# A change to a kernel

A Trainium2 kernel in raw Bass. Each change is traced through the code before it is run; then its result is given, and at the end why.

## The inputs

The reference program's inputs, by name, type and shape:

~~~text
L0_attn_x: float32 [4, 1024, 128]
L0_attn_W1: float32 [128, 256]
L0_attn_b1: float32 [256]
L0_attn_W2: float32 [128, 256]
L0_attn_b2: float32 [256]
L0_attn_conv_w: float32 [256, 4]
L0_attn_conv_b: float32 [256]
L0_attn_A_log: float32 [256, 16]
L0_attn_x_proj_w: float32 [256, 96]
L0_attn_dt_proj_w: float32 [64, 256]
L0_attn_dt_proj_b: float32 [256]
L0_attn_D_skip: float32 [256]
L0_attn_Wo: float32 [256, 128]
L0_attn_bo: float32 [128]
L0_ffn_router_w: float32 [8, 128]
L0_ffn_gate_w: float32 [8, 352, 128]
L0_ffn_up_w: float32 [8, 352, 128]
L0_ffn_down_w: float32 [8, 128, 352]
L0_c: float32 [4, 128]
L0_wmod: float32 [128, 768]
~~~

## The kernel

This version passes the check below. Parts that the changes do not touch are left out, as marked.

~~~python
from contextlib import ExitStack
import concourse.bass as bass
from concourse import mybir
fp32 = mybir.dt.float32
int32 = mybir.dt.int32
ALU = mybir.AluOpType
ACT = mybir.ActivationFunctionType
AX = mybir.AxisListType
ds = bass.ds
P = 128
BATCH, SEQ, HID = 4, 1024, 128
MLP, NSTATE, DTRANK, CONVK = 256, 16, 64, 4
EXPERTS, INTER, TOPK = 8, 352, 2
NTOK = BATCH * SEQ
HALVES = MLP // P
BANK = 512
CH = SEQ // P
SEG = SEQ // BANK
SEGS = NTOK // BANK
CS = BANK // P
STEPS = SEGS * NSTATE
# ... lines 22 to 24 left out
RING, S_SLOTS, DBU_BANKS, DA_SLOTS, C_GROUP, LAG = 6, 3, 3, 6, 4, 3
INNER = [(c * P, min(P, INTER - c * P)) for c in range(-(-INTER // P))]
NIN = len(INNER)
XS_SLOTS = 4
SHARED = BATCH - 1
def tiles_for(rows):
    return rows * TOPK * SEQ // P + EXPERTS - 1
SHARED_TILES, LAST_TILES = -(-tiles_for(SHARED) // XS_SLOTS) * XS_SLOTS, tiles_for(1)
TILES = SHARED_TILES + LAST_TILES
# ... lines 34 to 39 stand in the diff
        eng.wait_ge(signal, count)
def pool_chunks(k):
    s = k // NSTATE
    return 1 + k % 2 if s < 2 else k % 2 if s == SEGS - 1 else 1
def act_scaled(k):
    return sum(CS - pool_chunks(j) for j in range(k + 1))
def pool_scaled(k):
    return sum(pool_chunks(j) > 0 for j in range(k + 1))
# ... lines 48 to 53 stand in the diff
            return ctx.enter_context(nc.sbuf_tensor(name, shape, dt))
        def sem(name):
            return ctx.enter_context(nc.semaphore(name))
        xT = sb("xT", [P, NTOK])
        ident = sb("ident", [P, P])
# ... lines 59 to 65 stand in the diff
        w2 = sb("w2", [P, MLP])
        wo = sb("wo", [P, HALVES, HID])
        xproj = sb("xproj", [P, HALVES, PROJ])
        dtw = sb("dtw", [DTRANK, MLP])
# ... lines 70 to 80 left out
        cT = sb("cT", [P, BATCH])
        siluc = sb("siluc", [P, BATCH])
        mod = sb("mod", [P, 6, BATCH])
        modt = sb("modt", [P, 2, BATCH])
        gabo = sb("gabo", [P, BATCH])
        gahalf = sb("gahalf", [P, BATCH])
# ... lines 87 to 97 stand in the diff
        sq = [sb(f"sq{k}", [P, BANK]) for k in range(2)]
        hT = [sb(f"hT{k}", [P, HALO + BANK]) for k in range(2)]
        small = sb("small", [P, 2, 3, CS])
        u = sb("u", [P, 2, HALVES, BANK])
        gate = sb("gate", [P, 3, HALVES, BANK])
# ... lines 103 to 108 left out
        delta = sb("delta", [P, 2, HALVES, BANK])
        S = sb("S", [P, S_SLOTS, CS, MLP])
        dA = sb("dA", [P, DA_SLOTS, BANK])
        Cb = sb("Cb", [P, 2, C_GROUP, BANK])
        ring = sb("ring", [P, RING, HALVES, BANK])
# ... lines 114 to 120 stand in the diff
        stat = sb("stat", [P, 3, CS])
        prob = sb("prob", [P, SW])
        ahead = sb("ahead", [P, SW * EXPERTS])
        chosen = sb("chosen", [P, TOPK, RW])
        both = sb("both", [P, RW + RW + EXPERTS])
        ntile = sb("ntile", [P, EXPERTS])
        firsts = sb("firsts", [P, EXPERTS])
        starts = sb("starts", [P, EXPERTS])
        ends = sb("ends", [P, EXPERTS])
# ... lines 130 to 141 stand in the diff
        expert = sb("expert", [P, TILES], int32)
        ring_all = ring[:, :, :, :].rearrange("p r a t -> p (r a t)")
        wmod = ring_all[:, 0:6 * P].rearrange("p (k m) -> p k m", k=6)
        w1 = ring_all[:, 2 * BANK:2 * BANK + MLP]
        convb = ring_all[:, 4 * BANK:4 * BANK + MLP * CONVK]
        down_w = soft[:, :, :, :].rearrange("p k a t -> p (k a t)").rearrange("p (c m) -> p c m", c=NIN)
        experts_w = gateup_w[:, 0:EXPERTS * 2 * INTER].rearrange("p (e k i) -> p e k i", e=EXPERTS, k=2)
        GATH_SLOTS = 16
        gath = ring_all[:, 0:GATH_SLOTS * TOPK * HID].rearrange("p (q j h) -> p q j h", j=TOPK, h=HID)
        mix = ring_all[:, GATH_SLOTS * TOPK * HID:GATH_SLOTS * TOPK * HID + CH * HID].rearrange("p (c h) -> p c h", h=HID)
# ... lines 152 to 158 stand in the diff
        both_w = tiles_of(s_all, 4 * NIN * P, 2, INTER + NIN * P)
        psum = ctx.enter_context(nc.psum_tensor("psum", [P, 8 * BANK], fp32))
        def bank(i, n=1):
            return psum[:, i * BANK:(i + n) * BANK]
        PY = bank(0, 2)
        PYc = PY.rearrange("p (c m) -> p c m", c=CS)
        FB, FA, FT = bank(5), bank(6), bank(7)
# ... lines 166 to 168 left out
        PX, PM = bank(6)[:, 0:P], bank(7)
# ... lines 170 to 175 left out
        PIECES = ["fmean", "fvar", "frstd", "u0", "u1", "gate0", "gate1", "uT0", "uT1",
                  "xproj", "bt", "dt0", "dt1", "dT0", "dT1",
                  "yT0", "yT1", "wo", "tmean", "tvar", "trstd", "logit", "rows", "prefix"]
        filled = {n: sem(f"{n}_filled") for n in PIECES}
        read = {n: sem(f"{n}_read") for n in PIECES}
        loaded = {n: sem(f"load_{n}") for n in ("c", "attn", "gateup", "down")}
        loaded_x = [sem(f"loaded_x{b}") for b in range(BATCH)]
        zeroed = sem("zeroed")
        setup = sem("setup")
        siluc_ready, mod_filled, mod_step, a_exp, corr_ready, corr_filled, const_ready = (
            sem(n) for n in ("siluc_ready", "mod_filled", "mod_step", "a_exp", "corr_ready", "corr_filled", "const_ready"))
        sq_ready, lnv_ready, y0_ready, newton, halo_ready, h_ready = (
            [sem(f"{n}{k}") for k in range(2)] for n in ("sq_ready", "lnv_ready", "y0_ready", "newton", "halo_ready", "h_ready"))
        tanh_u, u_ready, gabo_added = sem("tanh_u"), sem("u_ready"), sem("gabo_added")
        av_ready, e_ready, lw_ready, w_ready, softplus_step, delta_ready = (
            sem(n) for n in ("av_ready", "e_ready", "lw_ready", "w_ready", "softplus_step", "delta_ready"))
        c_stored, c_loaded = sem("c_stored"), [sem(f"c_loaded{k}") for k in range(2)]
# ... lines 193 to 214 stand in the diff
        MOD_STEPS = 23
        CONSTS = 7
        PLACE_STEPS = 4
# ... lines 218 to 221 left out
        def writes(b):
            return 16 * b * TOPK * CS
# ... lines 224 to 228 left out
        SHARED_SEGS = SHARED * SEG
# ... lines 230 to 232 left out
        def tile_schedule(eng, tile, beside, combine):
            for t in range(MIX_STEP + BATCH * CH + 4):
# ... lines 235 to 237 left out
                if t < TILES + 2:
                    rnd = min(t // XS_SLOTS, (TILES - 1) // XS_SLOTS)
# ... lines 240 to 243 left out
        def _(sp):
            sp.dma_start(cT[:, :], cT_d).then_inc(loaded["c"], 16)
            sp.dma_start(wmod, wmod_d.rearrange("h (k m) -> h k m", k=6)).then_inc(loaded["c"], 16)
            sp.dma_start(bo[:, :], bo_d).then_inc(loaded["c"], 16)
            sp.dma_start(xT[:, 0:SEQ], xT_d[:, 0:SEQ]).then_inc(loaded_x[0], 16)
            sp.dma_start(w1, w1_d).then_inc(loaded["attn"], 16)
            sp.dma_start(convb, conv_d.rearrange("d k -> (d k)").partition_broadcast(P)).then_inc(loaded["attn"], 16)
            sp.dma_start(conv[:, :, :], conv_d.rearrange("(a p) m -> p a m", p=P)).then_inc(loaded["attn"], 16)
            sp.dma_start(cols[:, :, :], cols_d.rearrange("p (k a) -> p k a", k=5)).then_inc(loaded["attn"], 16)
            sp.dma_start(A[:, :, :], alog_d.rearrange("(a p) m -> p a m", p=P)).then_inc(loaded["attn"], 16)
            sp.dma_start(w2[:, :], w2_d).then_inc(loaded["attn"], 16)
            sp.dma_start(xproj[:, :, :], xproj_d.rearrange("(a p) m -> p a m", p=P)).then_inc(loaded["attn"], 16)
            sp.dma_start(dtw[:, :], dtw_d).then_inc(loaded["attn"], 16)
            sp.dma_start(wo[:, :, :], wo_d.rearrange("(a p) m -> p a m", p=P)).then_inc(loaded["attn"], 16)
            sp.dma_start(router[:, :], router_d).then_inc(loaded["attn"], 16)
            for b in range(1, BATCH):
                sp.dma_start(xT[:, b * SEQ:(b + 1) * SEQ], xT_d[:, b * SEQ:(b + 1) * SEQ]).then_inc(loaded_x[b], 16)
            def store_rows(f):
                sp.wait_ge(read["xproj"], f + 1)
                sp.dma_start(c_rows[f * NSTATE:(f + 1) * NSTATE, :], xp[DTRANK + NSTATE:PROJ, :]).then_inc(c_stored, 16)
            def load_rows(group_):
                first = group_ * C_GROUP
                sp.wait_ge(c_stored, 16 * (first // NSTATE + 1))
                wait(sp, prod_ready, first - C_GROUP)
                sp.dma_start(Cb[:, group_ % 2, :, :].rearrange("p n t -> p (n t)"),
                             c_rows[first:first + C_GROUP, :].rearrange("n t -> (n t)").partition_broadcast(P)
                             ).then_inc(c_loaded[group_ % 2], 16)
            store_rows(0)
# ... lines 272 to 284 stand in the diff
                clear(i)
            for s in range(SEGS):
                if s + 1 < SEGS:
# ... lines 288 to 295 left out
                if s == SEGS - 1:
                    sp.wait_ge(delta_ready, SEGS * HALVES)
# ... lines 298 to 306 left out
                            clear(early + (group_ - 2) * 3 + i)
            sp.wait_ge(read["dT1"], SEGS)
            sp.wait_ge(table_cleared, 16 * CLEARS)
# ... lines 310 to 351 stand in the diff
            nc.gpsimd.memset(ones[:, :], 1.0).then_inc(setup, 1)
# ... lines 353 to 360 stand in the diff
                                    pattern=[[1, P]], channel_multiplier=-1).then_inc(setup, 1)
            nc.gpsimd.affine_select(out=before[:, :, :], in_=before[:, :, :], compare_op=ALU.is_gt, fill=0.0, base=0,
                                    pattern=[[1, EXPERTS], [-1, EXPERTS]], channel_multiplier=0).then_inc(setup, 1)
            nc.gpsimd.affine_select(out=late[:, :], in_=late[:, :], compare_op=ALU.is_gt, fill=0.0, base=HALO,
# ... lines 365 to 376 stand in the diff
                if front is not None and gap == 17:
                    pool.wait_ge(read["fmean"], front + 1)
                    nc.gpsimd.tensor_scalar(xT[:, cut(front)], xT[:, cut(front)], gabo[:, front // SEG:front // SEG + 1], None,
                                            ALU.add).then_inc(gabo_added, 1)
# ... lines 381 to 386 stand in the diff
                s, n = divmod(k, NSTATE)
                own = pool_chunks(k)
                if own:
                    if n == 0:
                        pool.wait_ge(read["bt"], s + 1)
                        pool.wait_ge(read["dT1"], s + 1)
                    wait(pool, turned_in, HALVES * (k - S_SLOTS + 1))
# ... lines 394 to 396 left out
            pool.wait_ge(mod_step, MOD_STEPS)
# ... lines 398 to 402 left out
            for k in range(STEPS):
# ... lines 404 to 407 left out
                if s % SEG == 0:
                    nc.gpsimd.tensor_copy(state[:, n, :], ring[:, k % RING, :, BANK - 1]).then_inc(kept, 1)
                    pool.wait_ge(kept, s // SEG * NSTATE + n + 1)
                group_, own = divmod(k, C_GROUP)
                pool.wait_ge(c_loaded[group_ % 2], 16 * (group_ // 2 + 1))
                nc.gpsimd.tensor_tensor(ring[:, k % RING], ring[:, k % RING],
                                        Cb[:, group_ % 2, own, :].unsqueeze(1).to_broadcast([P, HALVES, BANK]),
# ... lines 415 to 443 stand in the diff
                return nc.tensor.matmul(out, lhsT, rhs, start=start, stop=stop)
            def turn(out, block_in, start=True):
                return nc.tensor.matmul(out, block_in, ident[0:block_in.shape[0], 0:block_in.shape[0]],
                                        is_transpose=True, start=start, stop=True, skip_group_check=True)
            last_read = {"FA": None, "FB": None, "FT": None}
# ... lines 449 to 561 left out
            def prefix(call):
# ... lines 563 to 565 left out
                def work(out):
                    product(out[:, 0:width], below[:, :], both[:, RW:RW + width], True, False)
                    for j in range(1, chunks + 1):
                        at = RW - j * EXPERTS
# ... lines 570 to 572 left out
            def gap_work(gap, window):
                front_, inner_, tail_ = places(gap, window)
                call = routed(window)
# ... lines 576 to 646 left out
            def gate_up(k, par):
                pe.wait_ge(xt_read, k + 1)
                pe.wait_ge(weights_copied, k + 1)
                wait(pe, silu_ready, k - 1)
# ... lines 651 to 653 left out
                wait(pe, inner_ready, k - 1)
                if k == 1:
                    pe.wait_ge(y_out, SEGS)
# ... lines 657 to 659 left out
            def down(k, par, e):
# ... lines 661 to 663 left out
                wait(pe, o_read, k - 1)
# ... lines 665 to 667 left out
                last.then_inc(o_filled, 1)
            def combine(m):
                h, rest = divmod(m, CH // SEG)
                if rest == 0 and 1 <= h <= BATCH * SEG:
                    h -= 1
                    wait(pe, mt_read, h)
                    pe.wait_ge(mixed, (h + 1) * (CH // SEG * TOPK))
# ... lines 675 to 677 left out
            def tile(k, par, rnd):
                if k == SHARED_TILES:
                    pe.wait_ge(table, 3)
                if k + 1 < TILES:
                    slot = (par + 1) % XS_SLOTS
# ... lines 683 to 695 stand in the diff
            def square(name, f, k):
                act.wait_ge(read[name], f + 1)
                nc.scalar.activation(sq[k][:, :], xc[k][:, :], ACT.Square).then_inc(sq_ready[k], 1)
# ... lines 699 to 704 left out
            def modulate(name, f, k):
                b = f // SEG
                act.wait_ge(read[name], f + 1)
                nc.scalar.activation(hT[k][:, HALO:HALO + BANK], xc[k][:, :], ACT.Identity, scale=mod[:, 3 * k + 1, b:b + 1],
                                     bias=mod[:, 3 * k, b:b + 1]).then_inc(h_ready[k], 1)
            def front(gap, f):
# ... lines 711 to 716 left out
                if gap == 25:
                    wait(act, filled["gate1"], f)
                    old = zeros[:, 0:HALO] if f % SEG == 0 else hT[0][:, BANK:HALO + BANK]
                    nc.scalar.copy(hT[0][:, 0:HALO], old).then_inc(halo_ready[0], 1)
                    act.wait_ge(halo_ready[0], f + 1)
                    modulate("frstd", f, 0)
                if gap in (30, 3):
                    a = int(gap == 3)
                    act.wait_ge(filled[f"u{a}"], f + 1)
                    nc.scalar.activation(u[:, f % 2, a, :], FA, ACT.Tanh, scale=0.5, bias=zhalf[:, a:a + 1]
                                         ).then_inc(read[f"u{a}"], 1)
                if gap == 4:
                    act.wait_ge(read["u1"], f + 1)
# ... lines 730 to 737 left out
            def project(gap, f):
# ... lines 739 to 746 left out
                if gap in (13, 15):
                    a = (gap - 13) // 2
                    act.wait_ge(filled[f"dt{a}"], f + 1)
                    wait(act, delta_ready, f * HALVES)
                    nc.scalar.activation(ev[:, a, :], FB, ACT.Abs, bias=cols[:, 3, a:a + 1]).then_inc(av_ready, 1)
                    nc.scalar.activation(rv[:, a, :], FB, ACT.Relu, bias=cols[:, 3, a:a + 1]).then_inc(read[f"dt{a}"], 1)
# ... lines 753 to 759 left out
                if gap in (18, 21):
                    a = (gap - 18) // 3
                    act.wait_ge(read["dt1"], f + 1)
                    wait(act, delta_ready, f * HALVES + a)
                    nc.scalar.activation(FB, ev[:, a, :], ACT.Identity, bias=1.0).then_inc(w_ready, 1)
            def tail(gap, f):
                if gap == 6:
                    act.wait_ge(summed, NSTATE * HALVES * (f + 1))
                    nc.scalar.copy(ysb[:, :, :].rearrange("p c m -> p (c m)"), PY).then_inc(y_out, 1)
# ... lines 769 to 775 left out
            def routing(gap, f):
                if gap == 0:
                    act.wait_ge(route, f * ROUTE_STEPS + 2)
                    nc.scalar.activation(FT[:, 2 * SW:3 * SW], FT[:, SW:2 * SW], ACT.Exp).then_inc(prob_exp, 1)
                if gap == 6:
# ... lines 781 to 787 stand in the diff
                    routing(gap, window - 2)
                if tail_ is not None:
                    tail(gap, tail_)
# ... lines 791 to 794 left out
            def scale_in(k):
                s, n = divmod(k, NSTATE)
                if n == 0:
                    act.wait_ge(read["bt"], s + 1)
                    act.wait_ge(read["dT1"], s + 1)
                wait(act, turned_in, HALVES * (k - S_SLOTS + 1))
# ... lines 801 to 803 left out
            def decay(k, a):
# ... lines 805 to 807 left out
                wait(act, scanned, k * HALVES + a - DA_SLOTS + 1)
                nc.scalar.activation(dA[:, (k * HALVES + a) % DA_SLOTS, :], delta[:, s % 2, a, :], ACT.Exp,
                                     scale=A[:, a, n:n + 1]).then_inc(da_ready, 1)
            act.wait_ge(loaded["c"], 48)
            nc.scalar.activation(siluc[:, :], cT[:, :], ACT.Silu).then_inc(siluc_ready, 1)
            act.wait_ge(loaded["attn"], 16 * ATTN_LOADS)
# ... lines 814 to 820 stand in the diff
            for k in (0, 1):
                scale_in(k)
                for a in range(HALVES):
                    decay(k, a)
            for k in range(STEPS):
# ... lines 826 to 837 left out
            act.wait_ge(turned_in, STEPS * HALVES)
            act.wait_ge(loaded["gateup"], 32)
            act.wait_ge(group, GROUP_STEPS)
            def copy_weights(k, par):
                if k == SHARED_TILES:
                    act.wait_ge(table, 3)
                wait(act, u_filled, k - 1)
                e = act.value_load(expert[0:1, ds(k, 1)], min_val=0, max_val=EXPERTS - 1)
                nc.scalar.copy(both_w[:, par % 2, :], gateup_w[:, ds(e * 2 * INTER, INTER + NIN * P)]).then_inc(weights_copied, 1)
            copy_weights(0, 0)
            def tile(k, par, rnd):
                if k + 1 < TILES:
                    copy_weights(k + 1, par + 1)
                if k < TILES:
                    act.wait_ge(g_filled, k + 1)
                    wait(act, inner_ready, k - 1)
                    nc.scalar.activation(silu[:, par % 2, :], PG(par)[:, 0:NIN * P], ACT.Silu).then_inc(silu_ready, 1)
            def combine(m):
                h, rest = divmod(m - 3, CH // SEG)
# ... lines 857 to 863 left out
        def _(dve):
# ... lines 865 to 950 left out
            def routing(gap, f):
# ... lines 952 to 973 left out
                if gap == 4:
                    at = g * SW if b == BATCH - 1 else 0
# ... lines 976 to 991 left out
            def tile_places(total, most, then):
                over = past[:, 0:EXPERTS * most].rearrange("p (e k) -> p e k", e=EXPERTS)
                shape = [P, EXPERTS, most]
# ... lines 995 to 1001 left out
            def positions(call):
# ... lines 1003 to 1006 left out
                cut_ = slice(g * CS, g * CS + chunks)
                s = [call * PLACE_STEPS]
                def then(ins):
                    ins.then_inc(place, 1)
                    s[0] = s[0] + 1
                    dve.wait_ge(place, s[0])
                total = FT[:, width:width + EXPERTS]
                slot = FT[:, 2 * RW:2 * RW + width]
                picked = FT[:, 4 * RW:4 * RW + TOPK * width].rearrange("p (j w) -> p j w", j=TOPK)
                found = FT[:, 6 * RW:6 * RW + TOPK * chunks].rearrange("p (j c) -> p j c", j=TOPK)
                dve.wait_ge(filled["prefix"], call + 1)
# ... lines 1018 to 1021 left out
                then(V.tensor_tensor(by_expert(slot), by_expert(FT[:, 0:width]),
                                     starts[:, :].unsqueeze(1).to_broadcast([P, chunks, EXPERTS]), ALU.add))
                if not last:
                    then(V.tensor_tensor(starts[:, :], starts[:, :], total, ALU.add))
                then(V.tensor_tensor(picked, chosen[:, :, 0:width], slot.unsqueeze(1).to_broadcast([P, TOPK, width]), ALU.mult))
# ... lines 1027 to 1038 stand in the diff
                V.tensor_tensor(pt, tile_f[:, 0:n].unsqueeze(2).to_broadcast(shape),
                                ends[:, :].unsqueeze(1).to_broadcast(shape), ALU.is_ge).then_inc(signal, 1)
                dve.wait_ge(signal, count + 1)
                V.reduce_sum(expert_f[:, 0:n], pt, AX.X).then_inc(signal, 1)
                dve.wait_ge(signal, count + 2)
                V.scalar_tensor_tensor(expert[:, first:first + n], expert_f[:, 0:n], float(EXPERTS - 1), zeros[:, 0:n],
# ... lines 1045 to 1051 stand in the diff
                    ins.then_inc(group, 1)
                    s[0] += 1
                    if more:
# ... lines 1055 to 1063 stand in the diff
                if gap == 10:
                    shape = [P, EXPERTS, SHARED * CH]
                    then(V.tensor_tensor(over, free[:, :].unsqueeze(2).to_broadcast(shape),
                                         tile_128[:, 0:SHARED * CH].unsqueeze(1).to_broadcast(shape), ALU.is_gt), True)
                    then(V.reduce_sum(ntile[:, :], over, AX.X))
# ... lines 1069 to 1076 left out
                if gap == 14:
                    shape = [P, SHARED_TILES, EXPERTS]
# ... lines 1079 to 1082 left out
                if gap == 16:
                    then(V.scalar_tensor_tensor(expert[:, 0:SHARED_TILES], expert_f[:, :], float(EXPERTS - 1),
                                                zeros[:, 0:SHARED_TILES], ALU.min, ALU.add))
                if gap == 17:
                    then(V.tensor_tensor(pt, pt, free[:, :].unsqueeze(1).to_broadcast([P, SHARED_TILES, EXPERTS]), ALU.mult))
                if gap == 18:
# ... lines 1089 to 1103 stand in the diff
                call = routed(window)
                if 0 <= window - 2 < SEGS:
# ... lines 1106 to 1112 stand in the diff
                if inner_ is not None:
                    project(gap, inner_)
                if front_ is not None:
                    front(gap, front_)
            def scan(k, a):
                s, n = divmod(k, NSTATE)
                if a == 0:
                    wait(dve, summed, HALVES * (k - RING + 1))
                    if s % SEG:
                        dve.wait_ge(kept, s // SEG * NSTATE + n + 1)
                dve.wait_ge(turned_in, k * HALVES + a + 1)
                dve.wait_ge(da_ready, k * HALVES + a + 1)
                V.tensor_tensor_scan(ring[:, k % RING, a, :], dA[:, (k * HALVES + a) % DA_SLOTS, :], db(k, a),
                                     state[:, n, a:a + 1] if s % SEG else 0.0, ALU.mult, ALU.add).then_inc(scanned, 1)
            V.memset(mean_w[:, :], 1.0 / HID).then_inc(mod_step, 1)
            V.memset(eps[:, :], LN_EPS).then_inc(mod_step, 1)
            V.memset(half[:, :], 0.5).then_inc(mod_step, 1)
            V.memset(both[:, :], 0.0).then_inc(mod_step, 1)
            V.memset(corr_in[:, :, :], 0.0).then_inc(mod_step, 1)
# ... lines 1132 to 1140 stand in the diff
            V.tensor_copy(mod[:, :, :], bank(4)[:, 0:6 * BATCH].rearrange("p (k b) -> p k b", k=6)).then_inc(mod_step, 1)
            dve.wait_ge(mod_step, 13)
            gates = mod[:, 2:6:3, :]
            V.tensor_scalar(modt[:, :, :], gates, -1.0, 0.25, ALU.mult, ALU.max).then_inc(mod_step, 1)
            dve.wait_ge(mod_step, 14)
            V.tensor_tensor(modt[:, :, :], modt[:, :, :], gates, ALU.max).then_inc(mod_step, 1)
            V.tensor_scalar(mod[:, 1:5:3, :], mod[:, 1:5:3, :], 1.0, None, ALU.add).then_inc(mod_step, 1)
            dve.wait_ge(mod_step, 16)
            V.tensor_scalar(gates, gates, 0.0, 2.0, ALU.is_ge, ALU.mult).then_inc(mod_step, 1)
            dve.wait_ge(mod_step, 17)
            V.scalar_tensor_tensor(gates, gates, -1.0, modt[:, :, :], ALU.add, ALU.mult).then_inc(mod_step, 1)
            dve.wait_ge(mod_step, 18)
            V.tensor_scalar(gabo[:, :], mod[:, 2, :], bo[:, 0:1], None, ALU.mult).then_inc(mod_step, 1)
            V.tensor_scalar(gahalf[:, :], mod[:, 2, :], 0.5, None, ALU.mult).then_inc(mod_step, 1)
            dve.wait_ge(loaded["attn"], 16 * ATTN_LOADS)
            for a in range(HALVES):
                V.tensor_scalar(Ddiag[:, a, :], ident[:, :], cols[:, 4, a:a + 1], None, ALU.mult).then_inc(mod_step, 1)
            V.tensor_scalar(b2half[:, :], cols[:, 1, :], 0.5, None, ALU.mult).then_inc(mod_step, 1)
            dve.wait_ge(mod_step, MOD_STEPS)
# ... lines 1160 to 1162 left out
            V.reduce_sum(zhalf[:, :], conv[:, :, :], AX.X).then_inc(const_ready, 1)
# ... lines 1164 to 1168 left out
            V.tensor_tensor(zhalf[:, :], zhalf[:, :], cols[:, 2, :], ALU.add).then_inc(const_ready, 1)
# ... lines 1170 to 1190 left out
            def turned(k, par):
                dve.wait_ge(xt_filled, k + 1)
                wait(dve, u_filled, k - 1)
                V.tensor_copy(xsT[:, par % 2, :], PX).then_inc(xt_read, 1)
            def tile(k, par, rnd):
                if k + 1 < TILES:
                    turned(k + 1, par + 1)
# ... lines 1198 to 1204 stand in the diff
                    dve.wait_ge(u_filled, k + 1)
                    wait(dve, o_filled, k - 1)
                    V.tensor_tensor(innerT[:, par % 2, :], silu[:, par % 2, :], PU(par)[:, 0:NIN * P], ALU.mult
                                    ).then_inc(inner_ready, 1)
            def combine(m):
                b, c = divmod(m, CH)
                if m == 0:
# ... lines 1212 to 1221 stand in the diff
                h, rest = divmod(m - 1, CH // SEG)
                if rest == 0 and 1 <= h <= BATCH * SEG:
                    h -= 1
                    cut = slice(h * BANK, (h + 1) * BANK)
# ... lines 1226 to 1230 left out
def kernel(**inputs):
# ... lines 1232 to 1236 left out
    at, ff = "L0_attn_", "L0_ffn_"
# ... lines 1238 to 1253 left out
    token_tables, result_tables = (
        [nc.dram_tensor(f"{name}{k}", (n, HID), mb.dt.float32, kind="Internal").ap() for k, n in enumerate(sizes)]
# ... lines 1256 to 1260 left out
~~~

## The check

Each version is built for the chip and then run in the instruction-level simulator with its race detector on. The run must end, and the outputs must be finite and agree with the reference within bounds. A version can fail by a data race, a semaphore race, a deadlock, NaN or inf, wrong values, a read of memory that it has not written, or a refusal by the build. The simulator fills memory that was never written with NaN and refuses most reads of bytes that still belong to an earlier tile.

## Change 1, to the kernel above

~~~diff
--- before.py
+++ after.py
@@ -34,6 +34,7 @@
 REGION = SHARED * SEQ + P
 SPARE_TILES = SHARED_TILES - SHARED * TOPK * SEQ // P
 MIX_STEP = SHARED_TILES + 6
+ROW = HID + 8
 TAIL_GAP, TAIL_TILES = 7, 17
 def wait(eng, signal, count):
     if not (isinstance(count, int) and count <= 0):
@@ -48,6 +49,9 @@
 def adaln_kernel(nc, xT_d, w1_d, w2_d, wo_d, xproj_d, dtw_d, alog_d, conv_d, cols_d, bo_d, router_d,
                  gate_d, up_d, down_d, cT_d, wmod_d, outT_d, xs_d, ys_d):
     c_rows = nc.dram_tensor("c_rows", (SEGS * NSTATE, BANK), fp32, kind="Internal").ap()
+    token_rows = [nc.dram_tensor(f"token_rows{k}", (n, ROW), fp32, kind="Internal").ap()
+                  for k, n in enumerate((EXPERTS * REGION + SPARE_TILES * P, LAST_TILES * P))]
+    results = nc.dram_tensor("results", (TOPK * NTOK + TILES * P, HID), fp32, kind="Internal").ap()
     ctx = ExitStack()
     with ctx:
         def sb(name, shape, dt=fp32):
@@ -59,7 +63,7 @@
         mean_w = sb("mean_w", [P, P])
         ones = sb("ones", [P, P])
         below = sb("below", [P, P])
-        zeros = sb("zeros", [P, HID])
+        zeros = sb("zeros", [P, ROW])
         eps = sb("eps", [P, 1])
         half = sb("half", [P, 1])
         w1c = sb("w1c", [P, CONVK, MLP])
@@ -87,11 +91,13 @@
         before = sb("before", [P, EXPERTS, EXPERTS])
         tile_i = sb("tile_i", [P, SHARED_TILES], int32)
         tile_f = sb("tile_f", [P, SHARED_TILES])
+        place_i = sb("place_i", [P, TOPK * CH], int32)
+        place_f = sb("place_f", [P, TOPK, CH])
+        aside_i = sb("aside_i", [P, TILES], int32)
+        aside = sb("aside", [P, TILES])
         lane_i = sb("lane_i", [P, 1], int32)
-        lane_f = sb("lane_f", [P, 1])
         tile_128 = sb("tile_128", [P, SHARED_TILES])
         region_f = sb("region_f", [P, EXPERTS])
-        region_end = sb("region_end", [P, EXPERTS])
         region_1 = sb("region_1", [P, EXPERTS])
         HALO = CONVK - 1
         xc = [sb(f"xc{k}", [P, BANK]) for k in range(2)]
@@ -114,7 +120,7 @@
         state = sb("state", [P, NSTATE, HALVES])
         ysb = sb("ysb", [P, CS, MLP])
         yg = sb("yg", [P, HALVES, BANK])
-        h2r = sb("h2r", [P, CH, HID])
+        h2r = sb("h2r", [P, TOPK, CH, ROW])
         gateup_w = sb("gateup_w", [P, EXPERTS * 2 * INTER + NIN * P - INTER])
         RW = CH * EXPERTS
         SW = CS * EXPERTS
@@ -130,12 +136,9 @@
         totals = sb("totals", [P, EXPERTS])
         pairs8 = sb("pairs8", [P, EXPERTS, EXPERTS])
         pos = sb("pos", [P, TOPK, CH], int32)
-        pos_all = sb("pos_all", [P, SHARED * TOPK, CH])
-        pos_g = sb("pos_g", [P, BATCH * TOPK * CH], int32)
         free = sb("free", [P, EXPERTS])
-        shift = sb("shift", [P, SHARED * TOPK * CH * EXPERTS])
-        moved = sb("moved", [P, SHARED * TOPK * CH])
         tile_row = sb("tile_row", [P, SHARED_TILES], int32)
+        result_at = sb("result_at", [P, 2 * XS_SLOTS], int32)
         wsel = sb("wsel", [P, BATCH, TOPK, CH])
         past = sb("past", [P, SHARED_TILES * EXPERTS])
         expert_f = sb("expert_f", [P, SHARED_TILES])
@@ -152,7 +155,7 @@
         def tiles_of(area, at, count, width=P):
             return area[:, at:at + count * width].rearrange("p (k h) -> p k h", k=count)
         front_all = uT[:, :, :].rearrange("p c m -> p (c m)")
-        xs, xsT = tiles_of(front_all, 0, XS_SLOTS), tiles_of(front_all, XS_SLOTS * P, 2)
+        xs, xsT = tiles_of(front_all, 0, XS_SLOTS, ROW), tiles_of(front_all, (XS_SLOTS + 1) * P, 2)
         ob = tiles_of(xc[0], 0, XS_SLOTS)
         s_all = S[:, :, :, :].rearrange("p r c m -> p (r c m)")
         silu, innerT = (tiles_of(s_all, 2 * k * NIN * P, 2, NIN * P) for k in range(2))
@@ -193,22 +196,23 @@
         scaled_act, scaled_pool, turned_in, da_ready, scanned, kept, prod_ready, summed, y_out, x1_ready = (
             sem(n) for n in ("scaled_act", "scaled_pool", "turned_in", "da_ready", "scanned", "kept", "prod_ready", "summed",
                              "y_out", "x1_ready"))
-        route, prob_exp, chosen_ready, pos_ready, table_cleared, rowstep, place, table, group = (
-            sem(n) for n in ("route", "prob_exp", "chosen_ready", "pos_ready", "table_cleared",
+        route, prob_exp, chosen_ready, places_ready, table_cleared, rowstep, place, table, group = (
+            sem(n) for n in ("route", "prob_exp", "chosen_ready", "places_ready", "table_cleared",
                              "rowstep", "place", "table", "group"))
         written = [sem(f"written{g}") for g in range(SEG)]
         xs_loaded = [sem(f"xs_loaded{k}") for k in range(XS_SLOTS)]
         xt_filled, xt_read, weights_copied, g_filled, u_filled, silu_ready, inner_ready, o_filled, o_read = (
             sem(n) for n in ("xt_filled", "xt_read", "weights_copied", "g_filled", "u_filled", "silu_ready", "inner_ready",
                              "o_filled", "o_read"))
-        ys_stored = [sem(f"ys_stored{k}") for k in range(XS_SLOTS)]
-        gathered = [sem(f"gathered{k}") for k in range(GATH_SLOTS)]
+        given = [sem(f"given{k}") for k in range(XS_SLOTS)]
+        places_read = sem("places_read")
+        results_loaded = [sem(f"results_loaded{k}") for k in range(GATH_SLOTS // CS)]
         mixed, mt_filled, mt_read, stored = (
             sem(n) for n in ("mixed", "mt_filled", "mt_read", "stored"))
         ATTN_LOADS = 10
         FRONT = 13
-        SETUP = 12
-        TABLE_GAP, GROUP_STEPS = 9, 17
+        SETUP = 15
+        TABLE_GAP, GROUP_STEPS = 9, 13
         CLEAR_TILES = 8
         SHARED_CLEARS = -(-(EXPERTS * REGION // P + SPARE_TILES) // CLEAR_TILES)
         CLEARS = SHARED_CLEARS + -(-LAST_TILES // CLEAR_TILES)
@@ -272,13 +276,13 @@
             load_rows(0)
             load_rows(1)
             def clear(i):
-                table_, piece, tiles = (xs_d[0], i, EXPERTS * REGION // P + SPARE_TILES) if i < SHARED_CLEARS else (
-                    xs_d[1], i - SHARED_CLEARS, LAST_TILES)
+                table_, piece, tiles = (token_rows[0], i, EXPERTS * REGION // P + SPARE_TILES) if i < SHARED_CLEARS else (
+                    token_rows[1], i - SHARED_CLEARS, LAST_TILES)
                 first = piece * CLEAR_TILES
                 n = min(CLEAR_TILES, tiles - first)
                 sp.dma_start(table_[first * P:(first + n) * P, :].rearrange("(k p) h -> p k h", p=P),
-                             zeros[:, :].unsqueeze(1).to_broadcast([P, n, HID])).then_inc(table_cleared, 16)
-            sp.wait_ge(zeroed, 1)
+                             zeros[:, :].unsqueeze(1).to_broadcast([P, n, ROW])).then_inc(table_cleared, 16)
+            sp.wait_ge(zeroed, 2)
             per_seg = NSTATE // C_GROUP
             early = SHARED_CLEARS - 2 * per_seg * 3
             for i in range(early):
@@ -310,42 +314,43 @@
             for g in range(SEG):
                 sp.wait_ge(written[g], writes(SHARED))
             sp.wait_ge(group, GROUP_STEPS)
-            rounds, shared_rounds = -(-TILES // XS_SLOTS), SHARED_TILES // XS_SLOTS
-            def load(i, k, shared):
-                t = i * XS_SLOTS + k
+            def load(t):
+                shared = t < SHARED_TILES
                 row = (sp.value_load(tile_row[0:1, ds(t, 1)], min_val=0, max_val=EXPERTS * REGION + (SPARE_TILES - 1) * P)
                        if shared else (t - SHARED_TILES) * P)
-                if not isinstance(i, int) or i > 0:
-                    sp.wait_ge(xt_filled, t + (1 - XS_SLOTS))
-                sp.dma_start(xs[:, k, :], xs_d[1 - shared][ds(row, P), :]).then_inc(xs_loaded[k], 16)
-            for k in range(XS_SLOTS):
-                load(0, k, True)
-            def store(i, k, shared):
-                t = i * XS_SLOTS + k
-                sp.wait_ge(o_read, t + 1)
-                sp.dma_start(ys_d[1 - shared][ds((t if shared else t - SHARED_TILES) * P, P), :], ob[:, k, :]
-                             ).then_inc(ys_stored[k], 16)
-            for k in range(XS_SLOTS):
-                load(1, k, True)
-            cuts = [0, shared_rounds - 2, shared_rounds, rounds - 3]
-            for first, end in zip(cuts, cuts[1:]):
-                if first == shared_rounds - 2:
+                wait(sp, xt_filled, t - XS_SLOTS + 1)
+                wait(sp, places_read, t - XS_SLOTS + 1)
+                sp.dma_start(xs[:, t % XS_SLOTS, :], token_rows[1 - shared][ds(row, P), :]).then_inc(xs_loaded[t % XS_SLOTS], 16)
+            def load_results(h):
+                at = h % (GATH_SLOTS // CS)
+                wait(sp, mixed, TOPK * CS * (h - GATH_SLOTS // CS + 1))
+                for j in range(TOPK):
+                    first = j * NTOK + h * BANK
+                    sp.dma_start(gath[:, at * CS:(at + 1) * CS, j, :],
+                                 results[first:first + BANK, :].rearrange("(c p) h -> p c h", p=P)).then_inc(results_loaded[at], 16)
+            def results_given(tiles):
+                for k in range(XS_SLOTS):
+                    sp.wait_ge(given[k], 16 * len(range(k, tiles, XS_SLOTS)))
+            for t in range(TILES):
+                if t == SHARED_TILES:
                     for g in range(SEG):
                         sp.wait_ge(written[g], writes(BATCH))
-                for i in range(first, end):
-                    for k in range(XS_SLOTS):
-                        load(i + 2, k, first < shared_rounds - 2)
-                        store(i, k, first < shared_rounds)
-            for t in range((rounds - 3) * XS_SLOTS, TILES):
-                i, k = divmod(t, XS_SLOTS)
-                if t + 2 * XS_SLOTS < TILES:
-                    load(i + 2, k, False)
-                store(i, k, False)
-            for k in range(XS_SLOTS):
-                sp.wait_ge(ys_stored[k], 16 * len(range(k, TILES, XS_SLOTS)))
+                load(t)
+                if t == SHARED_TILES + 8:
+                    results_given(SHARED_TILES)
+                    sp.wait_ge(summed, STEPS * HALVES)
+                    for h in range(GATH_SLOTS // CS):
+                        load_results(h)
+                if t in (SHARED_TILES + 16, SHARED_TILES + 20):
+                    load_results((t - SHARED_TILES) // CS)
+            results_given(TILES)
+            for h in range(SHARED_SEGS, SEGS):
+                load_results(h)
         @block.gpsimd
         def _(pool):
-            nc.gpsimd.memset(zeros[:, :], 0.0).then_inc(zeroed, 1)
+            nc.gpsimd.memset(zeros[:, 0:HID], 0.0).then_inc(zeroed, 1)
+            nc.gpsimd.memset(zeros[:, HID:], float(2 * (TOPK * NTOK + TILES * P))).then_inc(zeroed, 1)
+            nc.gpsimd.memset(h2r[:, :, :, HID:], 0.0).then_inc(setup, 1)
             nc.gpsimd.memset(ident[:, :], 0.0).then_inc(setup, 1)
             nc.gpsimd.memset(below[:, :], 1.0).then_inc(setup, 1)
             nc.gpsimd.memset(before[:, :, :], 1.0).then_inc(setup, 1)
@@ -353,8 +358,10 @@
             nc.gpsimd.memset(late[:, :], 1.0).then_inc(setup, 1)
             nc.gpsimd.memset(gateup_w[:, EXPERTS * 2 * INTER:], 0.0).then_inc(setup, 1)
             nc.gpsimd.iota(tile_i[:, :], pattern=[[1, SHARED_TILES]], base=0, channel_multiplier=0).then_inc(setup, 1)
+            nc.gpsimd.iota(place_i[:, :], pattern=[[NTOK, TOPK], [P, CH]], base=0, channel_multiplier=1).then_inc(setup, 1)
+            nc.gpsimd.iota(aside_i[:, :], pattern=[[P, TILES]], base=TOPK * NTOK, channel_multiplier=1).then_inc(setup, 1)
             nc.gpsimd.iota(lane_i[:, :], pattern=[[1, 1]], base=0, channel_multiplier=1).then_inc(setup, 1)
-            pool.wait_ge(setup, 8)
+            pool.wait_ge(setup, 11)
             nc.gpsimd.affine_select(out=ident[:, :], in_=ident[:, :], compare_op=ALU.not_equal, fill=1.0, base=0,
                                     pattern=[[-1, P]], channel_multiplier=1).then_inc(setup, 1)
             nc.gpsimd.affine_select(out=below[:, :], in_=below[:, :], compare_op=ALU.is_gt, fill=0.0, base=0,
@@ -365,12 +372,20 @@
                                     pattern=[[-1, CONVK]], channel_multiplier=-1).then_inc(setup, 1)
             def scatter(b, c):
                 for j in range(TOPK):
-                    nc.gpsimd.indirect_dma_start(xs_d[int(b == BATCH - 1)],
+                    nc.gpsimd.indirect_dma_start(token_rows[int(b == BATCH - 1)],
                                                  bass.IndirectOffsetOnAxis(ap=pos[:, j, c:c + 1], axis=0),
-                                                 h2r[:, c, :], None).then_inc(written[c // CS], 16)
+                                                 h2r[:, j, c, :], None).then_inc(written[c // CS], 16)
+            def add_places(call, f):
+                b, g = divmod(f, SEG)
+                cut_ = slice(0, CH) if call == SHARED_SEGS else slice(g * CS, (g + 1) * CS)
+                for half_ in range(SEG) if call == SHARED_SEGS else (g,):
+                    wait(pool, written[half_], writes(b))
+                nc.gpsimd.tensor_scalar(h2r[:, :, cut_, HID], place_f[:, :, cut_], float(b * SEQ), None, ALU.add
+                                        ).then_inc(places_ready, 1)
             def scatter_ready(call, f):
                 pool.wait_ge(table_cleared, 16 * CLEARS if call == SHARED_SEGS else 16 * SHARED_CLEARS)
-                pool.wait_ge(pos_ready, call + 1)
+                pool.wait_ge(read["prefix"], call + 1)
+                pool.wait_ge(places_ready, call + 1)
                 pool.wait_ge(read["rows"], f + 1)
             def gap_work(gap, window):
                 front, _, _ = places(gap, window)
@@ -381,6 +396,7 @@
                 f = routed(window)
                 if f is not None and f < SHARED_SEGS and gap in (9, 14, 20, 26):
                     if gap == 9:
+                        add_places(f, f)
                         scatter_ready(f, f)
                     scatter(f // SEG, f % SEG * CS + (9, 14, 20, 26).index(gap))
             def scale_in(k):
@@ -415,29 +431,29 @@
                                         ALU.mult).then_inc(prod_ready, 1)
                 gap_work(2 * n, s)
                 gap_work(2 * n + 1, s)
-            scatter_ready(SHARED_SEGS, SEGS - 1)
-            for c in range(CH):
-                pool.wait_ge(o_filled, TAIL_TILES + 2 * c)
-                scatter(BATCH - 1, c)
-            for g in range(SEG):
-                pool.wait_ge(written[g], writes(BATCH))
-            pool.wait_ge(summed, STEPS * HALVES)
-            for b in range(BATCH):
-                shared = b < SHARED
-                if b in (0, SHARED):
-                    for k in range(XS_SLOTS):
-                        pool.wait_ge(ys_stored[k], 16 * len(range(k, SHARED_TILES if shared else TILES, XS_SLOTS)))
-                    pool.wait_ge(group, GROUP_STEPS)
-                    pool.wait_ge(read["prefix"], SHARED_SEGS + 1)
-                for c in range(CH):
-                    if shared:
-                        pool.wait_ge(o_filled, min(SHARED_TILES + b * CH + c, TILES))
-                    wait(pool, mixed, TOPK * (b * CH + c + 1 - GATH_SLOTS))
-                    for j in range(TOPK):
-                        i = (b * TOPK + j) * CH + c
-                        nc.gpsimd.indirect_dma_start(gath[:, (b * CH + c) % GATH_SLOTS, j, :], None, ys_d[1 - shared],
-                                                     bass.IndirectOffsetOnAxis(ap=pos_g[:, i:i + 1], axis=0)
-                                                     ).then_inc(gathered[(b * CH + c) % GATH_SLOTS], 16)
+            def read_places(t):
+                slot, rnd = t % XS_SLOTS, t // XS_SLOTS
+                pool.wait_ge(xs_loaded[slot], 16 * (rnd + 1))
+                wait(pool, given[slot], 16 * (rnd - 1))
+                nc.gpsimd.tensor_scalar(result_at[:, t % (2 * XS_SLOTS):t % (2 * XS_SLOTS) + 1], xs[:, slot, HID:HID + 1],
+                                        aside[:, t:t + 1], None, ALU.min).then_inc(places_read, 1)
+            add_places(SHARED_SEGS, SEGS - 1)
+            for t in range(2):
+                read_places(t)
+            for t in range(TILES):
+                if t + 2 < TILES:
+                    read_places(t + 2)
+                c, rest = divmod(t - TAIL_TILES - 1, 3)
+                if rest == 0 and 0 <= c < CH:
+                    if c == 0:
+                        scatter_ready(SHARED_SEGS, SEGS - 1)
+                    scatter(BATCH - 1, c)
+                pool.wait_ge(places_read, t + 1)
+                pool.wait_ge(o_read, t + 1)
+                nc.gpsimd.indirect_dma_start(results,
+                                             bass.IndirectOffsetOnAxis(ap=result_at[:, t % (2 * XS_SLOTS):t % (2 * XS_SLOTS) + 1],
+                                                                       axis=0),
+                                             ob[:, t % XS_SLOTS, :], None).then_inc(given[t % XS_SLOTS], 16)
         @block.tensor
         def _(pe):
             def product(out, lhsT, rhs, start=True, stop=True):
@@ -683,13 +699,13 @@
                     extra = 1 if par + 1 == XS_SLOTS else 0
                     pe.wait_ge(xs_loaded[slot], 16 * (rnd + extra + 1))
                     wait(pe, xt_read, k + 1)
-                    turn(PX, xs[:, slot, :]).then_inc(xt_filled, 1)
+                    turn(PX, xs[:, slot, 0:HID]).then_inc(xt_filled, 1)
                 if k < TILES:
                     gate_up(k, par)
                 if 0 <= k - 1 < TILES:
                     down(k - 1, par - 1, pe.value_load(expert[0:1, ds(k - 1, 1)], min_val=0, max_val=EXPERTS - 1))
             pe.wait_ge(xs_loaded[0], 16)
-            turn(PX, xs[:, 0, :]).then_inc(xt_filled, 1)
+            turn(PX, xs[:, 0, 0:HID]).then_inc(xt_filled, 1)
             tile_schedule(pe, tile, beside, combine)
         @block.scalar
         def _(act):
@@ -781,7 +797,9 @@
                     b, g = divmod(f, SEG)
                     act.wait_ge(filled["rows"], f + 1)
                     wait(act, written[g], writes(b))
-                    nc.scalar.copy(h2r[:, g * CS:(g + 1) * CS, :].rearrange("p c h -> p (c h)"), FT).then_inc(read["rows"], 1)
+                    nc.scalar.copy(h2r[:, :, g * CS:(g + 1) * CS, 0:HID],
+                                   FT.rearrange("p (c h) -> p c h", c=CS).unsqueeze(1).to_broadcast([P, TOPK, CS, HID])
+                                   ).then_inc(read["rows"], 1)
             def gap_work(gap, window):
                 front_, inner_, tail_ = places(gap, window)
                 if 0 <= window - 2 < SEGS:
@@ -814,7 +832,7 @@
             nc.scalar.activation(A[:, :, :], A[:, :, :], ACT.Exp).then_inc(a_exp, 1)
             act.wait_ge(mod_step, MOD_STEPS)
             act.wait_ge(const_ready, CONSTS)
-            act.wait_ge(zeroed, 1)
+            act.wait_ge(zeroed, 2)
             for window in (-2, -1):
                 for gap in range(GAPS):
                     gap_work(gap, window)
@@ -1027,12 +1045,9 @@
                 then(V.reduce_sum(found, picked.rearrange("p j (c e) -> p j c e", e=EXPERTS), AX.X))
                 for half_ in range(SEG) if last else (g,):
                     wait(dve, written[half_], writes(b))
-                V.tensor_copy(pos[:, :, cut_], found).then_inc(pos_ready, 1)
+                V.tensor_copy(pos[:, :, cut_], found).then_inc(read["prefix"], 1)
                 if last:
-                    V.tensor_copy(pos_g[:, SHARED * TOPK * CH:].rearrange("p (j c) -> p j c", j=TOPK), found).then_inc(read["prefix"], 1)
                     experts_of(SHARED_TILES, LAST_TILES, table, 0)
-                else:
-                    V.tensor_copy(pos_all[:, b * TOPK:(b + 1) * TOPK, cut_], found).then_inc(read["prefix"], 1)
             def experts_of(first, n, signal, count):
                 shape = [P, n, EXPERTS]
                 pt = past[:, 0:n * EXPERTS].rearrange("p (k e) -> p k e", e=EXPERTS)
@@ -1045,7 +1060,7 @@
                                        ALU.min, ALU.add).then_inc(signal, 1)
                 return pt
             def shared_table(gap):
-                s = [{9: 0, 10: 1, 11: 3, 12: 5, 13: 6, 14: 7, 15: 8, 16: 9, 17: 10, 18: 11, 19: 12, 20: 13, 21: 14, 22: 15}[gap]]
+                s = [{9: 0, 10: 1, 11: 3, 12: 5, 13: 6, 14: 7, 15: 8, 16: 9, 17: 10, 18: 11, 19: 12}[gap]]
                 if s[0]:
                     dve.wait_ge(group, s[0])
                 def then(ins, more=False):
@@ -1055,9 +1070,6 @@
                         dve.wait_ge(group, s[0])
                 over = past[:, 0:EXPERTS * SHARED * CH].rearrange("p (e k) -> p e k", e=EXPERTS)
                 pt = past[:, 0:SHARED_TILES * EXPERTS].rearrange("p (k e) -> p k e", e=EXPERTS)
-                n = SHARED * TOPK * CH
-                kept_at = pos_all[:, :, :].rearrange("p j c -> p (j c)")
-                sh = shift[:, :].rearrange("p (k e) -> p k e", e=EXPERTS)
                 if gap == 9:
                     dve.wait_ge(read["prefix"], SHARED_SEGS)
                     then(V.tensor_tensor(free[:, :], starts[:, :], region_f[:, :], ALU.subtract))
@@ -1089,15 +1101,6 @@
                     then(V.reduce_sum(expert_f[:, :], pt, AX.X))
                 if gap == 19:
                     then(V.tensor_tensor(tile_row[:, :], tile_128[:, :], expert_f[:, :], ALU.add))
-                if gap == 20:
-                    shape = [P, n, EXPERTS]
-                    then(V.tensor_tensor(sh, kept_at.unsqueeze(2).to_broadcast(shape),
-                                         region_end[:, :].unsqueeze(1).to_broadcast(shape), ALU.is_ge))
-                if gap == 21:
-                    then(V.tensor_tensor(sh, sh, free[:, :].unsqueeze(1).to_broadcast([P, n, EXPERTS]), ALU.mult))
-                if gap == 22:
-                    then(V.reduce_sum(moved[:, :], sh, AX.X), True)
-                    then(V.tensor_tensor(pos_g[:, 0:n], kept_at, moved[:, :], ALU.subtract))
                     assert s[0] == GROUP_STEPS, s
             def gap_work(gap, window):
                 front_, inner_, tail_ = places(gap, window)
@@ -1106,7 +1109,7 @@
                     routing(gap, window - 2)
                 if call is not None and gap == 7:
                     positions(call)
-                if window == SEGS - 1 and TABLE_GAP <= gap < TABLE_GAP + 14:
+                if window == SEGS - 1 and TABLE_GAP <= gap < TABLE_GAP + 11:
                     shared_table(gap)
                 if tail_ is not None:
                     tail(gap, tail_)
@@ -1132,9 +1135,9 @@
             dve.wait_ge(setup, SETUP)
             V.tensor_copy(tile_f[:, :], tile_i[:, :]).then_inc(mod_step, 1)
             V.tensor_scalar(tile_128[:, :], tile_i[:, :], float(P), None, ALU.mult).then_inc(mod_step, 1)
-            V.tensor_scalar(region_end[:, :], tile_i[:, 1:EXPERTS + 1], float(REGION), None, ALU.mult).then_inc(mod_step, 1)
             V.memset(region_1[:, :], float(REGION)).then_inc(mod_step, 1)
-            V.tensor_copy(lane_f[:, :], lane_i[:, :]).then_inc(mod_step, 1)
+            V.tensor_copy(place_f[:, :, :], place_i[:, :].rearrange("p (j c) -> p j c", j=TOPK)).then_inc(mod_step, 1)
+            V.tensor_copy(aside[:, :], aside_i[:, :]).then_inc(mod_step, 1)
             V.tensor_scalar(region_f[:, :], tile_i[:, 0:EXPERTS], float(REGION), None, ALU.mult).then_inc(mod_step, 1)
             V.tensor_scalar(starts[:, :], tile_i[:, 0:EXPERTS], float(REGION), None, ALU.mult).then_inc(mod_step, 1)
             dve.wait_ge(mod_filled, 1)
@@ -1198,7 +1201,7 @@
                 if 0 <= k - 2 < TILES:
                     slot = (par - 2) % XS_SLOTS
                     dve.wait_ge(o_filled, k - 1)
-                    wait(dve, ys_stored[slot], 16 * (rnd + (-1 if par < 2 else 0)))
+                    wait(dve, given[slot], 16 * (rnd + (-1 if par < 2 else 0)))
                     V.tensor_copy(ob[:, slot, :], PO(par)).then_inc(o_read, 1)
                 if k < TILES:
                     dve.wait_ge(silu_ready, k + 1)
@@ -1212,10 +1215,11 @@
                     dve.wait_ge(prod_ready, STEPS)
                     dve.wait_ge(summed, STEPS * HALVES)
                 if b < BATCH:
+                    at = m % GATH_SLOTS // CS
                     wait(dve, mt_filled, (m - CH) // (CH // SEG) + 1)
-                    dve.wait_ge(gathered[m % GATH_SLOTS], 16 * TOPK * (m // GATH_SLOTS + 1))
-                    V.tensor_scalar(mix[:, c, :], gath[:, m % GATH_SLOTS, 0, :], wsel[:, b, 0, c:c + 1], None, ALU.mult
-                                    ).then_inc(mixed, 1)
+                    dve.wait_ge(results_loaded[at], 16 * TOPK * (m // GATH_SLOTS + 1))
+                    V.tensor_tensor(mix[:, c, :], gath[:, m % GATH_SLOTS, 0, :], wsel[:, b, 0, c:c + 1].to_broadcast([P, HID]),
+                                    ALU.mult).then_inc(mixed, 1)
                     dve.wait_ge(mixed, 2 * m + 1)
                     V.scalar_tensor_tensor(mix[:, c, :], gath[:, m % GATH_SLOTS, 1, :], wsel[:, b, 1, c:c + 1],
                                            mix[:, c, :], ALU.mult, ALU.add).then_inc(mixed, 1)
~~~

### Trace

**Step 1. Hunks in order.**
- `ROW = HID + 8` is 136.
- New DRAM: `token_rows0/1` and one `results` of 8192+79·128 = 18304 rows. SHARED_TILES is 56, LAST_TILES 23, TILES 79.
- `zeros` is widened. `place_i/f` and `aside_i/aside` are added; `lane_f` and `region_end` are removed.
- `h2r` gains a TOPK axis and ROW columns.
- `pos_all`, `pos_g`, `shift` and `moved` go; `result_at` comes.
- `xs` takes ROW-wide slots, and `xsT` moves to column 640.
- Semaphores: `places_ready`, `given`, `places_read` and `results_loaded` replace `pos_ready`, `ys_stored` and `gathered`. SETUP becomes 15, GROUP_STEPS 13.
- SP: clears are ROW wide, loads go tile by tile, stores are removed, `load_results` is added.
- Pool: memsets, iotas, `add_places`, `read_places`, and an indirect store of each result tile.
- PE: `xs[:, slot, 0:HID]`. ACT: broadcast copy into `h2r`, and `zeroed` 2.
- DVE: prefix bookkeeping, shorter `shared_table`, `given`, and `results_loaded` with a `tensor_tensor`.

**Step 2. Do the constants agree?**
- Pool setup increments before the wait: seven memsets (h2r, ident, below, before, ones, late, gateup_w) and four iotas make 11, as `pool.wait_ge(setup, 11)` asks. Four affine selects make 15.
- `mod_step`: five memsets, then tile_f, tile_128, region_1, place_f, aside, region_f and starts make 12, and the `mod` copy makes 13, which `dve.wait_ge(mod_step, 13)` expects. Two were removed and two added, so 23 stands.
- `shared_table` gap 19 starts at 12 and ends at 13. The assert now sits in that branch, and `TABLE_GAP + 11` stops at gap 19.

All counts match.

**Step 3. Space.** `h2r` grows by 4608 bytes, while `shift` returns 1536 and the position buffers several hundred more. The total cannot be formed. For the alias, `front_all` has 4·256 = 1024 columns; `xs` ends at 544 and `xsT` spans 640 to 896, so nothing overlaps or overflows.

**Step 4. Could the wider `xs` overwrite live `uT`?** Slot 3 now reaches columns 512 to 544, and `group` is complete at gap 19 instead of 22. SP first passes `sp.wait_ge(read["dT1"], SEGS)`. The readers of `uT` are in lines left out. The passing version already loaded columns 0 to 511 behind that wait while the last `scale_in` calls could still be running, so nothing printed shows a later reader of chunks 2 or 3. No fault can be shown here.

**Step 5. What does column HID hold?** Cleared rows carry 2·18304 = 36608. A token row carries j·4096 + c·128 + p from the iota, plus b·1024. Then `ALU.min` with `aside` = 8192 + 128t + p leaves 0..8191 for a token and sends an empty row to its private spare row. Maximum is 8192+78·128+127 = 18303, in bounds. Integers this small are exact in fp32, and destinations are unique within each DMA, as the Trainium skill's DMA page requires of an indirect scatter.

**Step 6. Who writes `h2r` before the scatter?**
- The Pool memset of columns HID onward is covered by setup 11.
- `add_places` reads `place_f`, which DVE wrote before MOD_STEPS; Pool waits for that.
- It rewrites column HID only after `written[half_]` reaches `writes(b)`, so older scatters have read it.
- ACT writes 0:HID, disjoint bytes, after `written[g]`.
- `scatter_ready` waits for `read["prefix"]` (the `pos` copy), `places_ready` and `read["rows"]`. For the last call they are 7, 7 and 8: six shared `add_places` calls plus one.

ACT's output is [P,2,4,128], and its input repeats FT by step 0, with 1024 elements on both sides. The scatter has all its bytes.

**Step 7. Slots and semaphores of the tile loop.** `load(4)` waits for `xt_filled` 1 and `places_read` 1, so both readers of slot 0 are finished. `read_places(8)` uses `result_at` column 0, last used by tile 0, and waits for `given[0]` ≥ 16.

Could tile 4's increments meet that wait early? Tile 4's store needs `o_read` 5, and DVE makes that copy only after `given[0]` ≥ 16 (step 6: rnd 1, par 2). Tile 0 has therefore finished before tile 4 is issued; one store per slot is in flight. At the end, step 80 copies tile 78: the clamped rnd is 19, and slot 2 has 19 earlier stores. Either form of par for that step gives slot 2, though its line is left out. Pool waits on `places_read` before the DMA reads `result_at`, so Pool program order is not relied upon.

**Step 8. Is there a cycle of waits?** Pool scatters at t = 18, 21, …, 39. At t=18 it has issued stores 0 to 17, so DVE can run until it needs `given` from tile 18, the copy of tile 22 at step 24. `TAIL_TILES` is 17, so the trailing routing appears to end before that; its placement is left out.

`load(56)` needs `written` at `writes(BATCH)`, given at Pool t=39. SP then issues loads up to 64, which needs `xt_filled` 61, PE step 59. `results_given(56)` needs the copy of tile 55, DVE step 57. Mixing m=0 belongs to step MIX_STEP = 62, after both. `load_results(4)` at t=72 wants `mixed` 8 (m=3, step 65). `load_results(5)` at 76 wants 16 (step 69). `results_given(79)` needs step 80, before m=24 at 86. The order is acyclic.

**Step 9. `gath` and its readers.** Each h contributes two DMAs, 32 counts; `16 * TOPK * (m // GATH_SLOTS + 1)` asks for 32 or 64, so both must finish. Reuse for h=4 waits for `mixed` 8, all reads of h=0. The ring alias waits for `summed`, whose last count follows all products. The `tensor_tensor` operands are SBUF from partition 0, in one quadrant.

**Step 10. Does reading `results` race with stores still running?** SP reads batches 0 to 2 from t=64 while Pool stores tiles 56 onward. Those tiles hold batch 3 in rows 3072..4095 and 7168..8191, or spare rows above 8191. SP reads h=0..5, rows 0..3071 and 4096..7167. The actual addresses are disjoint. Only a detector that took an indirect write as the whole tensor would object, and nothing printed says that it does.

**Step 11. Names.** Removed names have no printed use left. The outer tables are named `f"{name}{k}"` with the names left out, so a clash with `token_rows0` cannot be excluded or shown.

**Step 12. Forecast.** No fault was found. The riskiest new access is SP's read of `results` beside Pool's indirect stores; `results_given(SHARED_TILES)` closes it for the rows being read, and the remaining rows are disjoint. Remaining doubts are the detector's view of that single table and the unseen lines. The version is expected to pass.

Verdict before the run: it passes the check (chance of passing: 75 in 100).

### Result

The version passed the check.

## Why change 1 passed

A near version failed with a data race:

~~~text
RaceCondition: Single-core race (core 0)
WRITE(results) without proper synchronization with prior op WRITE(results) that updates given0 to 272, but this WRITE only waited on given0 >= 256. Both are SDMA packets (numbered per (queue, engine) ring, over the whole run, in the order their producers registered them): prior is packets on SWDGE queue 0 (qPoolDynamic) engines 10,11,12,13,14,15 (#128 on engine 0); current is packets on SWDGE queue 0 (qPoolDynamic) engines 8,9,10,11,12,13,14,15 (#131 on engine 0): the two DMAs spray these bytes over their engines differently (or the simulator does not know which engine moves which byte of one  [cut]
[cut]
~~~

From that version to this one:

~~~diff
--- before.py
+++ after.py
@@ -350,5 +350,5 @@
         def _(pool):
             nc.gpsimd.memset(zeros[:, 0:HID], 0.0).then_inc(zeroed, 1)
-            nc.gpsimd.memset(zeros[:, HID:], float(2 * TOPK * NTOK)).then_inc(zeroed, 1)
+            nc.gpsimd.memset(zeros[:, HID:], float(2 * (TOPK * NTOK + TILES * P))).then_inc(zeroed, 1)
             nc.gpsimd.memset(h2r[:, :, :, HID:], 0.0).then_inc(setup, 1)
             nc.gpsimd.memset(ident[:, :], 0.0).then_inc(setup, 1)
~~~

The easiest place to break is where rows without a token go. `read_places` computes min(column HID, `aside`), with `aside` = 8192 + 128t + p. Every empty lane is sure of a private row as long as the fill is no smaller than any `aside`, whose largest value is 18303.

`float(2 * (TOPK * NTOK + TILES * P))` is 36608, so `aside` always wins; token rows carry 0..8191 and win the other way. No two stores in flight then name one row.

The near version filled `zeros[:, HID:]` with 2·8192 = 16384. Tile 63 ends at 16383 and is still private. From tile 64, whose `aside` begins at 16384, every empty lane got row 16384. The message fits: `given0` at 272 is the 17th store of slot 0, which is tile 64. The later write had waited only for 256. It is likely one of tiles 65 to 67, since the store of tile 68 needs `o_read` 69, and DVE makes that copy after `given[0]` reaches 272.

The deciding rule comes from code and message: stores in flight together on different slots are unordered, so their rows must be disjoint. The Trainium skill's DMA page adds that nothing orders DMAs across engines and that indices within one scatter must be unique. Printed code reads no row of `results` above 8191; the near version's effect on a chip was not run.

The trace in hindsight. Step 5 decided it: it worked out the fill 36608 and the maximum `aside` 18303, and found a private spare row for each empty lane, although it used 18303 only for the bound of `results`. Step 7 covered the `result_at` and `ob` slots.

No step's conclusion proved false, but one detail of step 8 is off. With Pool held at t = 18, DVE stops in step 24 at `turned(25)`, before the copy of tile 22: `load(25)` waits for `places_read` 22, which Pool reaches only at t = 19. The stop is still in step 24, so the order that step 8 found stands.

The result settles step 10's doubt, since the checker did not object to SP reading `results` beside the indirect stores, and step 11's doubt about a table name. It also settles step 3's unformed space total for the build. Step 4 (readers of `uT`), step 7's form of par at step 80 and step 8's placement of the trailing routing rested on left-out lines.

To carry over. When a sentinel is clamped by a minimum to give each unused lane its own scatter row, compare the sentinel with the largest clamp value over the last tile, not only with the bound of the valid indices.
